# A change to a kernel

A Trainium2 kernel in raw Bass. Each change is traced through the code before it is run; then its result is given, and at the end why.

## The inputs

The reference program's inputs, by name, type and shape:

~~~text
L0_attn_x: float32 [1, 1024, 256]
L0_attn_wq: float32 [256, 2048]
L0_attn_w_down: float32 [256, 128]
L0_attn_w_up: float32 [128, 4096]
L0_attn_wo: float32 [2048, 256]
L0_ffn_router_w: float32 [64, 256]
L0_ffn_w1: float32 [64, 96, 256]
L0_ffn_v1: float32 [64, 96, 256]
L0_ffn_w2: float32 [64, 96, 256]
L0_c: float32 [1, 256]
L0_wmod: float32 [256, 1536]
L1_attn_ln_gamma: float32 [256]
L1_attn_ln_beta: float32 [256]
L1_attn_expand: float32 [1088, 256]
L1_attn_project: float32 [256, 512]
L1_attn_pos_mult: float32 []
L1_ffn_gate_w: float32 [8, 256]
L1_ffn_expert_wg: float32 [8, 352, 256]
L1_ffn_expert_wd: float32 [8, 256, 176]
L1_ffn_shared_wg: float32 [704, 256]
L1_ffn_shared_wd: float32 [256, 352]
L1_c: float32 [1, 256]
L1_wmod: float32 [256, 1536]
~~~

## The kernel

This version passes the check below. Parts that the changes do not touch are left out, as marked.

~~~python
from contextlib import ExitStack
import concourse.bass as bass
from concourse import mybir
F32 = mybir.dt.float32
F32R = mybir.dt.float32r
BF16 = mybir.dt.bfloat16
ALU = mybir.AluOpType
ACT = mybir.ActivationFunctionType
AX = mybir.AxisListType.X
P = 128
T = 1024
NT = T // P
D = 256
KD = D // P
H = 16
# ... lines 16 to 19 left out
E0, K0, F0, C0 = 64, 8, 96, 32
# ... lines 21 to 42 left out
def modulation(nc, src, cst, late, modv, s_col, x_res, load_sem, norm_sems, stats, mv):
    with ExitStack() as ctx:
        c_col = ctx.enter_context(nc.sbuf_tensor("c_col", [P, 2, KD], F32))
        s_wide = ctx.enter_context(nc.sbuf_tensor("s_wide", [P, KD, P], F32))
        wmod = ctx.enter_context(nc.sbuf_tensor("wmod", [P, KD, 6 * D], F32))
        gneg = ctx.enter_context(nc.sbuf_tensor("gneg", [P, 2, D], F32))
        gsign = ctx.enter_context(nc.sbuf_tensor("gsign", [P, 2, D], F32))
        ps = [ctx.enter_context(nc.psum_tensor(f"mod_ps{i}", [P, 512], F32)) for i in range(3)]
        c_loaded, wmod_loaded, const_loaded = (nc.alloc_semaphore(n) for n in ("c_loaded", "wmod_loaded", "const_loaded"))
        silu_done, wide_done, mod_ready, mod_copied, gate_step = (
            nc.alloc_semaphore(n) for n in ("silu_done", "wide_done", "mod_ready", "mod_copied", "gate_step"))
        with nc.Block() as block:
# ... lines 55 to 68 left out
            def _(act):
                act.wait_ge(c_loaded, 32)
                act.activation(s_col[:], c_col[:], ACT.Silu).then_inc(silu_done, 1)
            @block.tensor
            def _(pe):
                pe.wait_ge(wmod_loaded, 16)
                pe.wait_ge(wide_done, KD)
                for n in range(3):
                    for k in range(KD):
                        mm = pe.matmul(ps[n][:], s_wide[:, k, :], wmod[:, k, n * 512:(n + 1) * 512], start=(k == 0), stop=(k == KD - 1))
                    mm.then_inc(mod_ready, 1)
            @block.vector
            def _(dve):
                dve.wait_ge(silu_done, 1)
                for k in range(KD):
                    dve.tensor_copy(s_wide[:, k, :], s_col[:, 0, k:k + 1].to_broadcast([P, P])).then_inc(wide_done, 1)
                dve.wait_ge(load_sem, 16)
                for t in range(NT):
                    tile_stats(dve, norm_sems, norm_sems.norms, x_res[:, t, :], stats, mv, t)
                for n in range(3):
                    dve.wait_ge(mod_ready, n + 1)
                    dve.tensor_copy(modv[0][:, n * 512:(n + 1) * 512], ps[n][:]).then_inc(mod_copied, 1)
                dve.wait_ge(mod_copied, 3)
                finish_modulation(dve, modv[0][:].rearrange("p (a b d) -> p a b d", a=2, b=3), gneg, gsign, gate_step)
class NormSems:
# ... lines 94 to 100 stand in the diff
    dve.bn_aggr(mv[:, t, :], stats[:, t, :]).then_inc(sems.mv, 1)
def norm_tiles(nc, tag, sems, x, scale, shift, h, mv, eps_col, hT=None, ident=None, loads=None, next_stats=None):
    with ExitStack() as ctx:
        std = ctx.enter_context(nc.sbuf_tensor(f"{tag}_std", [P, NT], F32))
        rstd = ctx.enter_context(nc.sbuf_tensor(f"{tag}_rstd", [P, NT], F32))
        z = ctx.enter_context(nc.sbuf_tensor(f"{tag}_z", [P, NT, D], F32))
        ps = [ctx.enter_context(nc.psum_tensor(f"{tag}_ps{i}", [P, 512], F32)) for i in range(4)]
        norms, turns = sems.norms, sems.turns
        with nc.Block() as block:
            @block.sync
            def _(sp):
                if loads is not None:
                    loads(sp)
            @block.vector
            def _(dve):
# ... lines 116 to 124 stand in the diff
                    if next_stats is not None:
                        dve.wait_ge(sems.h, norms * NT + t + 1)
                        tile_stats(dve, sems, norms + 1, h[:, t, :], *next_stats, t)
            @block.scalar
            def _(act):
                act.activation(std[:], mv[:, :, 1], ACT.Sqrt, bias=eps_col[:]).then_inc(sems.std, 1)
                if hT is not None:
                    for t in range(NT):
                        act.wait_ge(sems.turned, turns + t + 1)
                        act.activation(hT[:, :, t * P:(t + 1) * P], ps[t % 4][:, 0:KD * P].rearrange("p (k c) -> p k c", k=KD),
                                       ACT.Copy).then_inc(sems.copied, 1)
            @block.tensor
            def _(pe):
                if hT is not None:
                    for t in range(NT):
                        pe.wait_ge(sems.h, norms * NT + t + 1)
                        if t >= 4:
                            pe.wait_ge(sems.copied, turns + t - 3)
                        for k in range(KD):
                            mm = pe.transpose(ps[t % 4][:, k * P:(k + 1) * P], h[:, t, k * P:(k + 1) * P], ident[:])
                        mm.then_inc(sems.turned, 1)
    sems.norms += 1
    sems.turns += NT if hT is not None else 0
def norm_turned(nc, tag, sems, x, scale, shift, hT, mv, ident, eps_col, loads=None):
    with ExitStack() as ctx:
        std = ctx.enter_context(nc.sbuf_tensor(f"{tag}_std", [P, NT], F32))
        rstd = ctx.enter_context(nc.sbuf_tensor(f"{tag}_rstd", [P, NT], F32))
        h = ctx.enter_context(nc.sbuf_tensor(f"{tag}_h", [P, NT, D], F32))
        cols = ctx.enter_context(nc.sbuf_tensor(f"{tag}_cols", [P, 2, KD], F32))
        ps = [[ctx.enter_context(nc.psum_tensor(f"{tag}_ps{k}{i}", [P, 512], F32)) for i in range(2)] for k in range(KD)]
        col_ps = ctx.enter_context(nc.psum_tensor(f"{tag}_col_ps", [P, 2, KD, P], F32))
        norms, turns, folded = sems.norms, sems.turns, sems.folded
        with nc.Block() as block:
            @block.sync
            def _(sp):
                if loads is not None:
                    loads(sp)
            @block.scalar
            def _(act):
                act.activation(std[:], mv[:, :, 1], ACT.Sqrt, bias=eps_col[:]).then_inc(sems.std, 1)
                act.wait_ge(sems.cols, 2 * folded + 2)
                for t in range(NT):
                    act.wait_ge(sems.turned, turns + t + 1)
                    act.activation(hT[:, 0, t * P:(t + 1) * P], ps[0][t % 2][:, 0:P], ACT.Identity, scale=cols[:, 0, 0:1],
                                   bias=cols[:, 1, 0:1]).then_inc(sems.copied, 1)
            @block.tensor
            def _(pe):
# ... lines 172 to 175 left out
                for t in range(NT):
                    pe.wait_ge(sems.h, norms * NT + t + 1)
                    if t >= 2:
                        pe.wait_ge(sems.copied, turns + t - 1)
                        pe.wait_ge(sems.copied_k1, folded * NT + t - 1)
                    for k in range(KD):
                        mm = pe.transpose(ps[k][t % 2][:, 0:P], h[:, t, k * P:(k + 1) * P], ident[:])
                    mm.then_inc(sems.turned, 1)
            @block.vector
            def _(dve):
                def fold(t):
                    dve.wait_ge(sems.turned, turns + t + 1)
                    dve.tensor_scalar(hT[:, 1, t * P:(t + 1) * P], ps[1][t % 2][:, 0:P], cols[:, 0, 1:2], cols[:, 1, 1:2],
# ... lines 189 to 197 stand in the diff
                    if t >= 2:
                        fold(t - 2)
                fold(NT - 2)
                fold(NT - 1)
    sems.norms += 1
    sems.turns += NT
    sems.folded += 1
def latent(nc, hT, ckvT, ckv, w_down, ident):
    with ExitStack() as ctx:
        ps = [ctx.enter_context(nc.psum_tensor(f"lat_ps{i}", [P, 512], F32)) for i in range(4)]
        lat_ready, lat_copied, turned, ckv_copied = (nc.alloc_semaphore("lat_" + n) for n in ("ready", "copied", "turned", "ckv_copied"))
        with nc.Block() as block:
            @block.tensor
            def _(pe):
                for c in range(2):
                    for k in range(KD):
                        mm = pe.matmul(ps[c][:], w_down[:, k, :], hT[:, k, c * 512:(c + 1) * 512], start=(k == 0), stop=(k == KD - 1))
                    mm.then_inc(lat_ready, 1)
                for c in range(2):
                    pe.wait_ge(lat_copied, c + 1)
                    for n in range(4):
                        mm = pe.transpose(ps[2 + c][:, n * P:(n + 1) * P], ckvT[:, (4 * c + n) * P:(4 * c + n + 1) * P], ident[:])
                    mm.then_inc(turned, 1)
            @block.vector
            def _(dve):
                for c in range(2):
                    dve.wait_ge(lat_ready, c + 1)
                    dve.tensor_copy(ckvT[:, c * 512:(c + 1) * 512], ps[c][:]).then_inc(lat_copied, 1)
            @block.scalar
            def _(act):
# ... lines 228 to 234 stand in the diff
        def ps(name):
            return ctx.enter_context(nc.psum_tensor(name, [P, 512], F32))
        w_qk = sb("w_qk", [P, KD + 1, DH])
        w_hi = [sb(f"w_hi{b}", [P, KD + 1, DH], F32R) for b in range(2)]
        w_lo = [sb(f"w_lo{b}", [P, KD + 1, DH], F32R) for b in range(2)]
        hT_hi, hT_lo = sb("hT_hi", [P, KD, T], F32R), sb("hT_lo", [P, KD, T], F32R)
# ... lines 241 to 247 stand in the diff
        probsT = [wv_t[:, b * NT:(b + 1) * NT, :] for b in range(2)]
        nmax, rowsum, rinv = sb("nmax", [P, 4]), sb("rowsum", [P, 4]), sb("rinv", [P, 4])
        s_ps = [ctx.enter_context(nc.psum_tensor(f"s_ps{b}", [P, 2, 512], F32)) for b in range(2)]
        t_ps, o_ps, pj_ps = [ps("t_ps0"), ps("t_ps1")], ps("o_ps"), ps("pj_ps")
        sems = []
        def sem(n):
            sems.append(nc.alloc_semaphore("a0_" + n))
            return sems[-1]
        w_ready = sem("w_ready")
# ... lines 257 to 284 left out
        def at(h, i, u):
# ... lines 286 to 304 left out
        with nc.Block() as block:
            @block.sync
            def _(sp):
                def load(h):
                    wait_pos(sp, w_split, h)
                    sp.dma_start(w_qk[:, 0:KD, :], wq_d[:, :, bass.ds(h * DH, DH)]).then_inc(w_ready, 16)
                    sp.dma_start(w_qk[:, KD, :], wk_d[:, bass.ds(h * DH, DH)]).then_inc(w_ready, 16)
                load(0)
                with sp.Fori(1, H) as h:
                    load(h)
# ... lines 315 to 386 left out
            def _(dve):
# ... lines 388 to 394 left out
                def step(h, i, u):
                    g = h * NT + i
                    h1, t1, _, _ = at(h, i - 1, u)
# ... lines 398 to 476 left out
            def _(pool):
# ... lines 478 to 480 left out
                def split_weights(h, u):
                    pool.wait_ge(w_hi_done, h + 1)
                    pool.tensor_tensor(w_lo[u][:], w_qk[:], w_hi[u][:], ALU.subtract).then_inc(w_split, 1)
                def split_qk(u, j, n):
                    pool.wait_ge(qk_hi_done, n + 1)
                    pool.tensor_tensor(qk_lo[u][:, j % 2, half(j)], rope_r[j % 2], qk_hi[u][:, j % 2, half(j)], ALU.subtract).then_inc(qk_split, 1)
                def step(h, i, u):
                    g = h * NT + i
                    h1, t1, _, _ = at(h, i - 1, u)
                    if real(h1):
# ... lines 491 to 493 left out
                        pool.tensor_scalar(p, p, rinv[:, t1 % 4:t1 % 4 + 1], 1.0, ALU.mult, ALU.mult).then_inc(norm_done, 1)
# ... lines 495 to 500 left out
                    if i == 2 and coming(h + 2):
                        split_weights(h + 2, u)
                split_weights(0, 0)
                pool.wait_ge(x_hi, 3)
                pool.tensor_tensor(hT_lo[:, :, half(2)], hT[:, :, half(2)], hT_hi[:, :, half(2)], ALU.subtract).then_inc(x_lo1, 1)
                split_weights(1, 1)
                for j in range(4):
                    rope_sum(j, j)
# ... lines 509 to 549 stand in the diff
                    dve.wait_ge(hi_done, t + 1)
# ... lines 551 to 556 stand in the diff
                split(2)
# ... lines 558 to 575 stand in the diff
        shifted, ex, marked = sb("r_shifted", [P, NT, E0]), sb("r_ex", [P, NT, E0]), sb("r_marked", [P, NT, E0])
        top = sb("r_top", [P, NT, K0])
        chosen, chosen_b = sb("r_chosen", [P, NT, E0]), sb("r_chosen_b", [P, NT, E0], BF16)
        off = sb("r_off", [P, NT, E0])
        wts, rest1, rest2 = sb("r_wts", [P, NT, E0]), sb("r_rest1", [P, NT, E0]), sb("r_rest2", [P, NT, E0])
        ps = [ctx.enter_context(nc.psum_tensor(f"r_ps{i}", [P, 512], F32)) for i in range(4)]
        (logits_ready, shifted_done, exp_done, step_done, chosen_done, pos_ready, place_done, turned, zeroed,
         pos_copied, wide_done, mod_ready, mod_copied) = (
            sem(n) for n in ("logits_ready", "shifted_done", "exp_done", "step_done", "chosen_done", "pos_ready",
                             "place_done", "turned", "zeroed", "pos_copied", "wide_done", "mod_ready", "mod_copied"))
        logits = ps[0][:].rearrange("p (n e) -> p n e", n=NT)
        pos = ps[1][:].rearrange("p (n e) -> p n e", n=NT)
        def piece(i):
            return info[:].rearrange("p n b j -> p (n b) j")[:, :, i:3 * EPB:3]
        def by_block(x):
            return x[:].rearrange("p n (b e) -> p (n b) e", e=EPB)
# ... lines 592 to 597 stand in the diff
                pe.wait_ge(loaded, 16 * 5)
                for n in range(NT):
                    for k in range(KD):
                        mm = pe.matmul(logits[:, n, :], hT[:, k, n * P:(n + 1) * P], rw[:, k, :], start=(k == 0), stop=(k == KD - 1))
                mm.then_inc(logits_ready, 1)
                pe.wait_ge(wide_done, KD)
                for n in range(3):
                    for k in range(KD):
                        mm = pe.matmul(mod_ps[n][:], s_wide[:, k, :], wmod[:, k, n * 512:(n + 1) * 512], start=(k == 0), stop=(k == KD - 1))
# ... lines 607 to 614 left out
                for n in range(NT):
                    mm = pe.transpose(ps[2 + n // 4][0:E0, (n % 4) * P:(n % 4 + 1) * P], place[:, n, :], ident[:])
                    if n % 4 == 3:
                        mm.then_inc(turned, 1)
            @block.scalar
            def _(act):
                for k in range(KD):
                    act.activation(s_wide[:, k, :], s_col[:, 1, k:k + 1].to_broadcast([P, P]), ACT.Copy).then_inc(wide_done, 1)
# ... lines 623 to 632 left out
            def _(pool):
                pool.memset(posT[:], 0.0).then_inc(zeroed, 1)
                pool.wait_ge(loaded, 16 * 5)
                pool.tensor_copy(info[:, :, :, 3 * EPB:INFO], tok_id[:].unsqueeze(2).to_broadcast([P, NT, NSB, 2])).then_inc(zeroed, 1)
# ... lines 637 to 669 left out
class ExpertLoads0:
    RING = 4
    def __init__(self, nc, ctx, src, ident):
        def sb(name, shape, dt=F32):
            return ctx.enter_context(nc.sbuf_tensor(name, shape, dt))
        self.src, self.ident = src, ident
        self.w_up = [sb(f"e_up{i}", [P, EPB, KD, 2 * F0]) for i in range(self.RING)]
        self.w_dn = [sb(f"e_dn{i}", [F0, EPB, D]) for i in range(self.RING)]
        self.sel, self.c_col = sb("e_sel", [P, NSB, P], BF16), sb("e_c", [P, 1])
        self.slot_c, self.own = sb("slot_c", [P, C0]), sb("e_own", [P, 3 * EPB])
        self.w_ready = [nc.alloc_semaphore(f"e0_w_ready{i}") for i in range(self.RING)]
        self.const_ready, self.y_ready = nc.alloc_semaphore("e0_const_ready"), nc.alloc_semaphore("e0_y_ready")
    def constants(self, sp):
        for dst, name in ((self.sel, "sel_b"), (self.c_col, "c_col"), (self.slot_c, "slot_c"), (self.own, "own_w")):
            sp.dma_start(dst[:], self.src[name]).then_inc(self.const_ready, 16)
# ... lines 685 to 688 left out
def experts0(nc, src, load, norm_sems, stats, mv, h_rows, place, info, slot_c, own, posT, mod1, gate, x_res):
    with ExitStack() as ctx:
        def sb(name, shape, dt=F32):
            return ctx.enter_context(nc.sbuf_tensor(name, shape, dt))
        def sem(n):
            return nc.alloc_semaphore("e0_" + n)
        w_up, w_dn, sel, c_col = load.w_up, load.w_dn, load.sel, load.c_col
        w_ready, const_ready, y_ready = load.w_ready, load.const_ready, load.y_ready
# ... lines 697 to 710 left out
        turn_ps = ctx.enter_context(nc.psum_tensor("e_turn_ps", [P, 512], F32))
# ... lines 712 to 723 left out
        def turns(b):
# ... lines 725 to 728 left out
            def _(sp):
                for b in range(load.RING, NSB):
                    load(sp, b, b % load.RING)
# ... lines 732 to 856 left out
            def _(pool):
                for m in range(NSB):
                    pool.wait_ge(number_done, m + 1)
                    wait_pos(pool, turned, m - 4 + AHEAD)
                    pool.indirect_dma_start(slots_x[m % 4][:], None, h_rows[:, :],
                                            bass.IndirectOffsetOnAxis(ap=number[:, m:m + 1], axis=0)).then_inc(x_loaded[m % 4], 16)
                for q in range(NT // 2):
                    pool.wait_ge(gated, q + 1)
                    x = x_res[:, 2 * q:2 * q + 2, :]
                    pool.tensor_tensor(x, x, part[:, q], ALU.add).then_inc(added, 1)
def project1(nc, w_loaded, pos_loaded, w, pm, hT, qT, kT, value, catT, bias, mask_b):
    VAL, PRE = EXP1 - D, EXP1
    with ExitStack() as ctx:
        def sb(name, shape, dt=F32):
            return ctx.enter_context(nc.sbuf_tensor(name, shape, dt))
        def sem(n):
            return nc.alloc_semaphore("p1_" + n)
# ... lines 874 to 876 left out
        ps = [ctx.enter_context(nc.psum_tensor(f"p1_ps{i}", [P, 512], F32)) for i in range(8)]
# ... lines 878 to 881 left out
        hi_done, lo_done, qk_hi = (sem(n) for n in ("hi_done", "lo_done", "qk_hi"))
        qk_ready, qk_copied, v_ready, v_gate, v_done, l_ready, l_gate, l_done = (
            sem(n) for n in ("qk_ready", "qk_copied", "v_ready", "v_gate", "v_done", "l_ready", "l_gate", "l_done"))
        with nc.Block() as block:
# ... lines 886 to 918 left out
            def _(act):
# ... lines 920 to 926 left out
                for j in range(2):
                    for c in range(2):
                        act.wait_ge(qk_ready, 2 * j + c + 1)
                        act.activation((kT if j else qT)[:, c * 512:(c + 1) * 512], ps[2 * j + c][0:3 * QK1, :], ACT.Copy,
                                       scale=1.0 if j else QK1 ** -0.5).then_inc(qk_hi, 1)
# ... lines 932 to 942 left out
            def _(pool):
                pool.wait_ge(hi_done, 1)
                pool.tensor_tensor(w_lo[:], w_v, w_hi[:], ALU.subtract).then_inc(lo_done, 1)
# ... lines 946 to 976 left out
        def sb(name, shape, dt=F32):
            return ctx.enter_context(nc.sbuf_tensor(name, shape, dt))
# ... lines 979 to 982 left out
        probs = [sb(f"probs1_{i}", [P, T]) for i in range(3)]
        probsT = [sb(f"probs1T{i}", [P, NT, P]) for i in range(2)]
        nmax, rowsum, rinv = sb("nmax1", [P, NT]), sb("rowsum1", [P, NT]), sb("rinv1", [P, NT])
# ... lines 986 to 990 left out
        w_loaded, s_ready, biased, max_done, exp_done, recip_done, norm_done, pv_done, o_copied, y_ready, y_step, added = (
            sem(n) for n in ("w_loaded", "s_ready", "biased", "max_done", "exp_done", "recip_done", "norm_done", "pv_done",
                             "o_copied", "y_ready", "y_step", "added"))
# ... lines 994 to 1002 left out
            def _(sp):
                sp.dma_start(proj[:], src["project_t"]).then_inc(w_loaded, 16)
                for b in range(2):
                    weights.load(sp, b, b)
# ... lines 1007 to 1093 left out
            def _(pool):
                for i in range(NT):
                    pool.wait_ge(recip_done, i + 1)
                    p = probs[i % 3][:, 0:(i + 1) * P]
                    pool.tensor_scalar(p, p, rinv[:, i:i + 1], 1.0, ALU.mult, ALU.mult).then_inc(norm_done, 1)
                for b in range(2):
                    pool.wait_ge(weights.ready[b], 32)
                    weights.split_up(pool, b, b)
def route1(nc, loaded, rw, hT, combT_hi, combT_lo, h_hi, h_lo, ident):
    with ExitStack() as ctx:
        def sb(name, shape, dt=F32):
            return ctx.enter_context(nc.sbuf_tensor(name, shape, dt))
        comb = sb("comb", [P, NT, NE1])
        one_t = sb("one_t", [P, E1])
        nmax, total, inv, best2, above_n, wsum = (sb(f"r1_{n}", [P, NT]) for n in ("nmax", "total", "inv", "second", "above_n", "wsum"))
        shifted, prob, above, equal, rank, ok, wts = (sb(f"r1_{n}", [P, NT, E1]) for n in
                                                      ("shifted", "prob", "above", "equal", "rank", "ok", "wts"))
        top = sb("r1_top", [P, NT, 8])
        ps = ctx.enter_context(nc.psum_tensor("r1_ps", [P, 512], F32))
        turn_ps = [ctx.enter_context(nc.psum_tensor(f"r1_turn_ps{i}", [P, 512], F32)) for i in range(2)]
        logits_ready, shifted_done, exp_done, step_done, split_done, comb_done, comb_turned, comb_hi, comb_lo = (
            nc.alloc_semaphore("r1_" + n) for n in ("logits_ready", "shifted_done", "exp_done", "step_done", "split_done", "comb_done", "comb_turned", "comb_hi", "comb_lo"))
        comb_zeroed = nc.alloc_semaphore("r1_comb_zeroed")
        logits = ps[:, 0:NT * E1].rearrange("p (n e) -> p n e", n=NT)
        def wide(col):
# ... lines 1119 to 1133 left out
            def _(act):
                act.activation(h_hi[:], hT[:], ACT.Copy).then_inc(split_done, 1)
                act.wait_ge(shifted_done, 1)
                act.activation(prob[:], shifted[:], ACT.Exp).then_inc(exp_done, 1)
                for j in range(2):
                    act.wait_ge(comb_turned, j + 1)
                    act.wait_ge(comb_zeroed, 2)
                    act.activation(combT_hi[0:NE1, j * 512:(j + 1) * 512], turn_ps[j][0:NE1, :], ACT.Copy).then_inc(comb_hi, 1)
            @block.gpsimd
            def _(pool):
                pool.memset(combT_hi[:].bitcast(F32), 0.0).then_inc(comb_zeroed, 1)
                pool.memset(combT_lo[:].bitcast(F32), 0.0).then_inc(comb_zeroed, 1)
                pool.wait_ge(split_done, 1)
                pool.tensor_tensor(h_lo[:], hT[:], h_hi[:], ALU.subtract).then_inc(split_done, 1)
# ... lines 1148 to 1185 left out
class ExpertWeights1:
    def __init__(self, nc, ctx, src):
        def sb(name, shape, dt=F32):
            return [ctx.enter_context(nc.sbuf_tensor(f"{name}{i}", shape, dt)) for i in range(2)]
        self.src = src
        self.wu, self.wd = sb("wu", [P, WU1]), sb("wd", [P, D])
        self.wu_hi, self.wu_lo, self.wd_hi, self.wd_lo = (
            sb(n, shape, F32R) for n, shape in (("wu_hi", [P, WU1]), ("wu_lo", [P, WU1]), ("wd_hi", [P, D]), ("wd_lo", [P, D])))
        self.ready = [nc.alloc_semaphore(f"w1_ready{i}") for i in range(2)]
        self.up_hi, self.up_split, self.dn_split = (nc.alloc_semaphore("w1_" + n) for n in ("up_hi", "up_split", "dn_split"))
    def load(self, sp, c, b):
        wait_pos(sp, self.up_split, c - 1)
        sp.dma_start(self.wu[b][:], self.src["w_up1"][:, bass.ds(c, 1)].rearrange("p a i -> p (a i)")).then_inc(self.ready[b], 16)
        wait_pos(sp, self.dn_split, c - 1)
        sp.dma_start(self.wd[b][:], self.src["w_dn1"][:, bass.ds(c, 1)].rearrange("p a d -> p (a d)")).then_inc(self.ready[b], 16)
# ... lines 1201 to 1204 left out
def experts1(nc, weights, h_hi, h_lo, combT_hi, combT_lo, gate, x_res, out):
    with ExitStack() as ctx:
        def sb(name, shape, dt=F32):
            return ctx.enter_context(nc.sbuf_tensor(name, shape, dt))
        def sem(n):
            return nc.alloc_semaphore("e1_" + n)
# ... lines 1211 to 1218 left out
        dn_hi, gate_ready, lin_ready, wt_ready, sil_done, glu_done, act_done, hi_done, lo_done, dn_done, gated, added = (
# ... lines 1220 to 1233 left out
        with nc.Block() as block:
            @block.sync
            def _(sp):
                with sp.Fori(1, NC1 // 2) as pair:
                    for b in range(2):
                        weights.load(sp, 2 * pair + b, b)
                rows = out.rearrange("o (n p) d -> p (o n) d", p=P)
                for q in (0, 2, 1, 3):
                    sp.wait_ge(added if q < 2 else added_late, q % 2 + 1)
                    sp.dma_start(rows[:, 2 * q:2 * q + 2, :], x_res[:, 2 * q:2 * q + 2, :]).then_inc(stored, 16)
                sp.wait_ge(stored, 16 * NT // 2)
# ... lines 1245 to 1265 left out
            def _(pe):
# ... lines 1267 to 1272 left out
                def step(c, b):
# ... lines 1274 to 1286 left out
                    if real(c - 1):
                        first, last = isinstance(c, int) and c == 1, isinstance(c, int) and c == NC1
# ... lines 1289 to 1298 left out
            def _(act):
                def step(c, b):
                    if not real(c):
                        return
                    for q in range(UNITS + 1):
# ... lines 1304 to 1308 left out
                        if q >= 1:
                            act.wait_ge(act_done, n)
                            wait_pos(act, dn_done, c - 1)
                            act.activation(a_hi[b][:, (q - 1) * W:q * W], act_w[(q - 1) % 2][:], ACT.Copy).then_inc(hi_done, 1)
                steps(act, step)
            @block.vector
            def _(dve):
                def step(c, b):
                    if not real(c):
                        return
                    for q in range(UNITS + 1):
                        n = UNITS * c + q
                        if q < UNITS:
# ... lines 1322 to 1324 left out
                            dve.tensor_tensor(glu[q % 2][:], sil[q % 2][:], bank(b, q, 1)[:], ALU.mult).then_inc(glu_done, 1)
                        if q >= 1:
                            cols = slice((q - 1) * W, q * W)
                            dve.wait_ge(hi_done, n)
                            dve.tensor_tensor(a_lo[b][:, cols], act_w[(q - 1) % 2][:], a_hi[b][:, cols], ALU.subtract).then_inc(lo_done, 1)
                        if q < UNITS:
                            dve.wait_ge(glu_done, n + 1)
                            dve.wait_ge(wt_ready, n + 1)
                            wait_pos(dve, lo_done, n - 1)
                            dve.tensor_tensor(act_w[q % 2][:], glu[q % 2][:], bank(b, q, 2)[:], ALU.mult).then_inc(act_done, 1)
                steps(dve, step)
                dve.wait_ge(dn_done, NC1)
                for q in range(NT // 2):
                    dve.tensor_tensor(part[:, q], sum_ps[:, q], gate.unsqueeze(1).to_broadcast([P, 2, D]), ALU.mult).then_inc(gated, 1)
                dve.wait_ge(gated, NT // 2)
# ... lines 1340 to 1374 stand in the diff
        def sb(name, shape, dt=F32):
            return ctx.enter_context(nc.sbuf_tensor(name, shape, dt))
        weights = ExpertWeights1(nc, ctx, src)
        layer1(nc, src, norm_sems, stats, mv, x_res, row, ident, mask_b, eps_col, weights)
        if stop < 4:
            return
        h_hi, h_lo = sb("h3_hi", [P, KD, T], F32R), sb("h3_lo", [P, KD, T], F32R)
        combT_hi, combT_lo = sb("combT_hi", [P, T], F32R), sb("combT_lo", [P, T], F32R)
        rw = sb("rw1", [P, KD, E1])
        with nc.sbuf_tensor("h3T", [P, KD, T], F32) as hT:
            rw_loaded = nc.alloc_semaphore("r1_loaded")
            norm_turned(nc, "ln4", norm_sems, x_res, row(1, 4), row(1, 3), hT, mv, ident, eps_col,
                        lambda sp: sp.dma_start(rw[:], src["gate_t"]).then_inc(rw_loaded, 16))
            route1(nc, rw_loaded, rw, hT, combT_hi, combT_lo, h_hi, h_lo, ident)
        experts1(nc, weights, h_hi, h_lo, combT_hi, combT_lo, row(1, 5), x_res, out)
def layer1(nc, src, norm_sems, stats, mv, x_res, row, ident, mask_b, eps_col, weights):
    with ExitStack() as ctx:
        def sb(name, shape, dt=F32):
            return ctx.enter_context(nc.sbuf_tensor(name, shape, dt))
        rows = sb("ln_rows", [P, 2, D])
        hm, hT, mv2 = sb("hm", [P, NT, D]), sb("h2T", [P, KD, T]), sb("mv2", [P, NT, 2])
        qT, kT, value, catT = sb("q1T", [3 * QK1, T], F32R), sb("k1T", [3 * QK1, T], F32R), sb("value", [P, NT, D]), sb("catT", [P, 4, T])
        bias = sb("bias", [P, T])
        w, pm = sb("expand", [P, KD, 6 * QK1 + 2 * EXP1]), sb("pm", [P, 1])
        rows_loaded, w_loaded, pos_loaded = (nc.alloc_semaphore("p1_" + n) for n in ("rows_loaded", "w_loaded", "pos_loaded"))
        def load_rows(sp):
# ... lines 1401 to 1404 left out
            sp.dma_start(bias[:], src["rel"]).then_inc(pos_loaded, 16)
            sp.wait_ge(rows_loaded, 32)
        norm_tiles(nc, "ln2", norm_sems, x_res, row(1, 1), row(1, 0), hm, mv, eps_col, loads=load_rows, next_stats=(stats, mv2))
        norm_turned(nc, "ln3", norm_sems, hm, rows[:, 0, :], rows[:, 1, :], hT, mv2, ident, eps_col)
        project1(nc, w_loaded, pos_loaded, w, pm, hT, qT, kT, value, catT, bias, mask_b)
        attend1(nc, src, weights, norm_sems, stats, mv, qT, kT, value, catT, bias, hm, row(1, 2), x_res, ident)
# ... lines 1411 to 1413 left out
        def _(sp):
            sp.dma_start(out.rearrange("o (n p) d -> p (o n) d", p=P), x[:]).then_inc(stored, 16)
            sp.wait_ge(stored, 16)
def build(nc, src, out, stop=99):
    with ExitStack() as ctx:
        def sb(name, shape, dt=F32):
            return ctx.enter_context(nc.sbuf_tensor(name, shape, dt))
        x_res = sb("x_res", [P, NT, D])
        modv = [sb("modv0", [P, 6 * D])]
        ident, ident_b = sb("ident", [P, P]), sb("ident_b", [P, P], BF16)
        mask_b = sb("mask_b", [P, P], BF16)
        eps_col = sb("eps_col", [P, 1])
        s_col = sb("s_col", [P, 2, KD])
        stats, mv = sb("stats", [P, NT, 6]), sb("mv", [P, NT, 2])
        x_loaded = nc.alloc_semaphore("x_loaded")
        norm_sems = NormSems(nc)
# ... lines 1430 to 1444 stand in the diff
                modulation(nc, src, consts + [(w_down[:], "w_down_p")],
                           [(wo[:], "wo_p", late_loaded), (wv_t[:], "wv_t", late_loaded), (mask_w[:], "mask_w", rope_loaded), (rope[:], "rope", rope_loaded)],
# ... lines 1447 to 1457 stand in the diff
    import numpy as np
    a = {k: np.ascontiguousarray(v) for k, v in inputs.items()}
    f32 = np.float32
    wq = a["L0_attn_wq"].reshape(D, H, DH // 2, 2).transpose(0, 1, 3, 2).reshape(D, H * DH)
    wup = a["L0_attn_w_up"].reshape(P, H, 2, DH)
    wk = wup[:, :, 0].reshape(P, H, DH // 2, 2).transpose(0, 1, 3, 2).reshape(P, H * DH)
    inv_freq = (1.0 / 10000.0 ** (np.arange(0, DH, 2, dtype=f32) / f32(DH))).astype(f32)
    ang = np.arange(T, dtype=f32)[:, None] * inv_freq[None, :]
    cos, sin = np.cos(ang).astype(f32), np.sin(ang).astype(f32)
    table = np.stack([np.concatenate([cos.T, cos.T]), np.concatenate([sin.T, -sin.T])], axis=1)
# ... lines 1468 to 1480 left out
    out |= {
        "router_t": a["L0_ffn_router_w"].reshape(E0, KD, P).transpose(2, 1, 0),
        "ones_b": np.ones((P, P)).astype(bf), "before_b": upper.astype(bf),
        "slot_c": np.tile(np.arange(C0, dtype=f32), (P, 1)),
# ... lines 1485 to 1509 left out
def kernel(**inputs):
# ... lines 1511 to 1515 left out
    src = {n: nc.dram_tensor(f"in_{n}", a.shape, _mybir.dt.from_np(a.dtype), kind="ExternalInput").ap() for n, a in arrays.items()}
# ... lines 1517 to 1520 left out
~~~

## The check

Each version is built for the chip and then run in the instruction-level simulator with its race detector on. The run must end, and the outputs must be finite and agree with the reference within bounds. A version can fail by a data race, a semaphore race, a deadlock, NaN or inf, wrong values, a read of memory that it has not written, or a refusal by the build. The simulator fills memory that was never written with NaN and refuses most reads of bytes that still belong to an earlier tile.

## Change 1, to the kernel above

~~~diff
--- before.py
+++ after.py
@@ -94,7 +94,7 @@
     def __init__(self, nc):
         self.stats, self.mv, self.std, self.rstd, self.z, self.h, self.turned, self.copied, self.copied_k1, self.cols = (
             nc.alloc_semaphore("ln_" + n) for n in ("stats", "mv", "std", "rstd", "z", "h", "turned", "copied", "copied_k1", "cols"))
-        self.norms = self.turns = self.folded = 0
+        self.norms = self.turns = self.folded = self.tiled = 0
 def tile_stats(dve, sems, norm, x_t, stats, mv, t):
     dve.bn_stats(stats[:, t, :], x_t).then_inc(sems.stats, 1)
     dve.wait_ge(sems.stats, norm * NT + t + 1)
@@ -116,9 +116,9 @@
                 for t in range(NT):
                     dve.scalar_tensor_tensor(z[:, t, :], x[:, t, :], mv[:, t, 0:1], scale, ALU.subtract, ALU.mult).then_inc(sems.z, 1)
                     if t == 1:
-                        dve.wait_ge(sems.std, norms + 1)
+                        dve.wait_ge(sems.std, norms - sems.tiled + 1)
                         dve.reciprocal(rstd[:], std[:]).then_inc(sems.rstd, 1)
-                dve.wait_ge(sems.rstd, norms + 1)
+                dve.wait_ge(sems.rstd, norms - sems.tiled + 1)
                 for t in range(NT):
                     dve.wait_ge(sems.z, (norms - sems.folded) * NT + t + 1)
                     dve.scalar_tensor_tensor(h[:, t, :], z[:, t, :], rstd[:, t:t + 1], shift, ALU.mult, ALU.add).then_inc(sems.h, 1)
@@ -189,9 +189,9 @@
                                       ALU.mult, ALU.add).then_inc(sems.copied_k1, 1)
                 dve.wait_ge(sems.cols, 2 * folded + 1)
                 dve.tensor_copy(cols[:], col_ps[:, :, :, 0]).then_inc(sems.cols, 1)
-                dve.wait_ge(sems.std, norms + 1)
+                dve.wait_ge(sems.std, norms - sems.tiled + 1)
                 dve.reciprocal(rstd[:], std[:]).then_inc(sems.rstd, 1)
-                dve.wait_ge(sems.rstd, norms + 1)
+                dve.wait_ge(sems.rstd, norms - sems.tiled + 1)
                 dve.wait_ge(sems.cols, 2 * folded + 2)
                 for t in range(NT):
                     dve.tensor_scalar(h[:, t, :], x[:, t, :], mv[:, t, 0:1], rstd[:, t:t + 1], ALU.subtract, ALU.mult).then_inc(sems.h, 1)
@@ -228,7 +228,7 @@
                 for c in range(2):
                     act.wait_ge(turned, c + 1)
                     act.activation(ckv[:, 4 * c:4 * c + 4, :], ps[2 + c][:].rearrange("p (n l) -> p n l", n=4), ACT.Copy).then_inc(ckv_copied, 1)
-def attention0(nc, src, hT, ckvT, ckv, outT, wv_t, wo, late_loaded, rope, rope_loaded, ident, mask_w):
+def attention0(nc, src, hT, ckvT, ckv, outT, wv_t, wo, late_loaded, rope, rope_loaded, ident, mask_w, wide):
     with ExitStack() as ctx:
         def sb(name, shape, dt=F32):
             return ctx.enter_context(nc.sbuf_tensor(name, shape, dt))
@@ -241,7 +241,7 @@
         ckvT_hi, ckvT_lo = sb("ckvT_hi", [P, T], F32R), sb("ckvT_lo", [P, T], F32R)
         qk_hi = [sb(f"qk_hi{b}", [P, 2, T], F32R) for b in range(2)]
         qk_lo = [sb(f"qk_lo{b}", [P, 2, T], F32R) for b in range(2)]
-        probs = [sb(f"probs{b}", [P, (5 + b) * P]) for b in range(4)]
+        probs = [wide[:, at * P:(at + 5 + b) * P] for b, at in enumerate((0, 5, 11, 18))]
         rope_a = [hT[:, 0, b * 512:(b + 1) * 512] for b in range(2)]
         rope_b = [hT[:, 1, b * 512:(b + 1) * 512] for b in range(2)]
         rope_r = [ckvT[:, b * 512:(b + 1) * 512] for b in range(2)]
@@ -509,41 +509,81 @@
                     split_qk(0, j, j)
                 steps(pool, step)
     return sems
-def output0(nc, done_sems, norm_sems, stats, mv, outT, wo, gate, x_res):
+class Routing:
+    def __init__(self, sb, tok_T, table, wide):
+        self.hT, self.h = tok_T, table[:].rearrange("p a (n d) -> p (a n) d", d=D)
+        self.wmod = wide[:, 0:KD * 6 * D].rearrange("p (k n) -> p k n", k=KD)
+        self.rw, self.tok_id = sb("rw", [P, KD, E0]), sb("tok_id", [P, NT, 2], BF16)
+        self.ones_b, self.before_b = sb("ones_b", [P, P], BF16), sb("before_b", [P, P], BF16)
+def output0(nc, src, done_sems, norm_sems, stats, mv, outT, wo, gate, x_res, scale, shift, routing, ident, eps_col):
     with ExitStack() as ctx:
         wo_hi, wo_lo = (ctx.enter_context(nc.sbuf_tensor(f"wo_{n}", [P, H, D], F32R)) for n in ("hi", "lo"))
         o_hi, o_lo = ([ctx.enter_context(nc.sbuf_tensor(f"o_{n}{i}", [P, H, P], F32R)) for i in range(2)] for n in ("hi", "lo"))
         part = [ctx.enter_context(nc.sbuf_tensor(f"wo_part{i}", [P, D], F32)) for i in range(2)]
+        z = [ctx.enter_context(nc.sbuf_tensor(f"wo_z{i}", [P, D], F32)) for i in range(2)]
+        std, rstd = (ctx.enter_context(nc.sbuf_tensor(f"wo_{n}", [P, NT], F32)) for n in ("std", "rstd"))
         ps = [ctx.enter_context(nc.psum_tensor(f"wo_ps{i}", [P, 512], F32)) for i in range(2)]
-        y_ready, gated, added, hi_done, lo_done = (nc.alloc_semaphore("wo_" + n) for n in ("ready", "gated", "added", "hi_done", "lo_done"))
+        turn_ps = [ctx.enter_context(nc.psum_tensor(f"wo_turn_ps{i}", [P, 512], F32)) for i in range(4)]
+        y_ready, gated, added, hi_done, lo_done, std_done, rstd_done, z_done = (
+            nc.alloc_semaphore("wo_" + n) for n in ("ready", "gated", "added", "hi_done", "lo_done", "std_done", "rstd_done", "z_done"))
+        loaded, h_stored = nc.alloc_semaphore("r0_loaded"), nc.alloc_semaphore("r0_h_stored")
+        routing.loaded, routing.h_stored = loaded, h_stored
+        routing.h_rows = nc.dram_tensor("h1_rows", (T, D), F32).ap()
+        norms, turns, h, hT = norm_sems.norms, norm_sems.turns, routing.h, routing.hT
         def tile(t):
             return outT[:, :, t * P:(t + 1) * P]
         with nc.Block() as block:
+            @block.sync
+            def _(sp):
+                for dst, name in ((routing.rw, "router_t"), (routing.ones_b, "ones_b"), (routing.before_b, "before_b"),
+                                  (routing.tok_id, "tok_id"), (routing.wmod, "wmod1_p")):
+                    sp.dma_start(dst[:], src[name]).then_inc(loaded, 16)
+                for t in range(NT):
+                    sp.wait_ge(norm_sems.h, norms * NT + t + 1)
+                    sp.dma_start(routing.h_rows[t * P:(t + 1) * P, :], h[:, t, :]).then_inc(h_stored, 16)
             @block.gpsimd
             def _(pool):
                 nc.clear_and_free_semaphores(done_sems)
             @block.scalar
             def _(act):
                 act.activation(wo_hi[:], wo[:], ACT.Copy).then_inc(hi_done, 1)
-                for t in range(1, NT):
+                for t in range(1, NT + 3):
                     if t >= 3:
-                        act.wait_ge(y_ready, t - 1)
-                    act.activation(o_hi[t % 2][:], tile(t), ACT.Copy).then_inc(hi_done, 1)
+                        act.wait_ge(norm_sems.turned, turns + t - 2)
+                        act.activation(hT[:, :, (t - 3) * P:(t - 2) * P], turn_ps[(t - 3) % 4][:, 0:KD * P].rearrange("p (k c) -> p k c", k=KD),
+                                       ACT.Copy).then_inc(norm_sems.copied, 1)
+                    if t < NT:
+                        if t >= 3:
+                            act.wait_ge(y_ready, t - 1)
+                        act.activation(o_hi[t % 2][:], tile(t), ACT.Copy).then_inc(hi_done, 1)
+                    if 2 <= t < NT + 2:
+                        act.wait_ge(norm_sems.mv, norms * NT + t - 1)
+                        act.activation(std[:, t - 2:t - 1], mv[:, t - 2, 1:2], ACT.Sqrt, bias=eps_col[:]).then_inc(std_done, 1)
             @block.tensor
             def _(pe):
+                def turn(t):
+                    pe.wait_ge(norm_sems.h, norms * NT + t + 1)
+                    if t >= 4:
+                        pe.wait_ge(norm_sems.copied, turns + t - 3)
+                    for k in range(KD):
+                        mm = pe.transpose(turn_ps[t % 4][:, k * P:(k + 1) * P], h[:, t, k * P:(k + 1) * P], ident[:])
+                    mm.then_inc(norm_sems.turned, 1)
                 for t in range(NT):
                     if t >= 1:
                         pe.wait_ge(lo_done, t + 1)
                     if t >= 2:
                         pe.wait_ge(gated, t - 1)
-                    for h in range(H):
+                    for hd in range(H):
                         if t == 0:
-                            mm = pe.matmul(ps[0][:, 0:D], outT[:, h, 0:P], wo[:, h, :], start=(h == 0), stop=(h == H - 1))
+                            mm = pe.matmul(ps[0][:, 0:D], outT[:, hd, 0:P], wo[:, hd, :], start=(hd == 0), stop=(hd == H - 1))
                             continue
                         for n, (o, w) in enumerate(((o_hi, wo_hi), (o_hi, wo_lo), (o_lo, wo_hi))):
-                            mm = pe.matmul(ps[t % 2][:, 0:D], o[t % 2][:, h, :], w[:, h, :],
-                                           start=(h == 0 and n == 0), stop=(h == H - 1 and n == 2))
+                            mm = pe.matmul(ps[t % 2][:, 0:D], o[t % 2][:, hd, :], w[:, hd, :],
+                                           start=(hd == 0 and n == 0), stop=(hd == H - 1 and n == 2))
                     mm.then_inc(y_ready, 1)
+                    if t >= 1:
+                        turn(t - 1)
+                turn(NT - 1)
             @block.vector
             def _(dve):
                 def split(t):
@@ -551,6 +591,14 @@
                     if t >= 3:
                         dve.wait_ge(y_ready, t - 1)
                     dve.tensor_tensor(o_lo[t % 2][:], tile(t), o_hi[t % 2][:], ALU.subtract).then_inc(lo_done, 1)
+                def norm(t):
+                    dve.wait_ge(norm_sems.mv, norms * NT + t + 1)
+                    dve.scalar_tensor_tensor(z[t % 2][:], x_res[:, t, :], mv[:, t, 0:1], scale, ALU.subtract, ALU.mult).then_inc(z_done, 1)
+                    dve.wait_ge(std_done, t + 1)
+                    dve.reciprocal(rstd[:, t:t + 1], std[:, t:t + 1]).then_inc(rstd_done, 1)
+                    dve.wait_ge(rstd_done, t + 1)
+                    dve.wait_ge(z_done, t + 1)
+                    dve.scalar_tensor_tensor(h[:, t, :], z[t % 2][:], rstd[:, t:t + 1], shift, ALU.mult, ALU.add).then_inc(norm_sems.h, 1)
                 dve.wait_ge(hi_done, 1)
                 dve.tensor_tensor(wo_lo[:], wo[:], wo_hi[:], ALU.subtract).then_inc(lo_done, 1)
                 split(1)
@@ -558,18 +606,24 @@
                 for t in range(NT):
                     dve.wait_ge(y_ready, t + 1)
                     dve.tensor_tensor(part[t % 2][:], ps[t % 2][:, 0:D], gate, ALU.mult).then_inc(gated, 1)
-                    if 3 <= t + 2 < NT:
-                        split(t + 2)
                     dve.wait_ge(gated, t + 1)
                     dve.tensor_tensor(x_res[:, t, :], x_res[:, t, :], part[t % 2][:], ALU.add).then_inc(added, 1)
                     dve.wait_ge(added, t + 1)
-                    tile_stats(dve, norm_sems, norm_sems.norms, x_res[:, t, :], stats, mv, t)
-def route0(nc, loaded, rw, ones_b, before_b, tok_id, wmod, s_col, mod1, hT, h_stored, info, place, posT, ident):
+                    tile_stats(dve, norm_sems, norms, x_res[:, t, :], stats, mv, t)
+                    if 3 <= t + 2 < NT:
+                        split(t + 2)
+                    norm(t)
+    norm_sems.norms += 1
+    norm_sems.tiled += 1
+    norm_sems.turns += NT
+def route0(nc, load, routing, s_col, mod1, info, place, posT, ident):
     with ExitStack() as ctx:
         def sb(name, shape, dt=F32):
             return ctx.enter_context(nc.sbuf_tensor(name, shape, dt))
         def sem(n):
             return nc.alloc_semaphore("r0_" + n)
+        rw, ones_b, before_b, tok_id, wmod = routing.rw, routing.ones_b, routing.before_b, routing.tok_id, routing.wmod
+        hT, loaded, h_stored = routing.hT, routing.loaded, routing.h_stored
         s_wide = sb("s_wide1", [P, KD, P])
         mod_ps = [ctx.enter_context(nc.psum_tensor(f"mod1_ps{i}", [P, 512], F32)) for i in range(3)]
         nmax, total, inv = sb("r_nmax", [P, NT]), sb("r_total", [P, NT]), sb("r_inv", [P, NT])
@@ -592,6 +646,9 @@
         with nc.Block() as block:
             @block.sync
             def _(sp):
+                load.constants(sp)
+                for b in range(load.RING):
+                    load(sp, b, b)
                 sp.wait_ge(h_stored, 16 * NT)
             @block.tensor
             def _(pe):
@@ -1340,35 +1397,15 @@
                 for q in range(2, NT // 2):
                     x = x_res[:, 2 * q:2 * q + 2, :]
                     dve.tensor_tensor(x, x, part[:, q], ALU.add).then_inc(added_late, 1)
-def rest(nc, src, norm_sems, stats, mv, x_res, row, modv, s_col, ident, mask_b, eps_col, out, stop):
+def rest(nc, src, norm_sems, stats, mv, x_res, row, modv, s_col, ident, mask_b, eps_col, out, stop, routing):
     with ExitStack() as ctx:
         def sb(name, shape, dt=F32):
             return ctx.enter_context(nc.sbuf_tensor(name, shape, dt))
         posT = sb("posT", [P, T], BF16)
         place, info = sb("place", [P, NT, E0]), sb("info", [P, NT, NSB, INFO], BF16)
         load = ExpertLoads0(nc, ctx, src, ident)
-        h_rows = nc.dram_tensor("h1_rows", (T, D), F32).ap()
-        with ExitStack() as routing:
-            h = routing.enter_context(nc.sbuf_tensor("h1", [P, NT, D], F32))
-            hT = routing.enter_context(nc.sbuf_tensor("h1T", [P, KD, T], F32))
-            rw = routing.enter_context(nc.sbuf_tensor("rw", [P, KD, E0], F32))
-            ones_b, before_b = (routing.enter_context(nc.sbuf_tensor(n, [P, P], BF16)) for n in ("ones_b", "before_b"))
-            tok_id = routing.enter_context(nc.sbuf_tensor("tok_id", [P, NT, 2], BF16))
-            wmod = routing.enter_context(nc.sbuf_tensor("wmod1", [P, KD, 6 * D], F32))
-            loaded, h_stored = nc.alloc_semaphore("r0_loaded"), nc.alloc_semaphore("r0_h_stored")
-            norms = norm_sems.norms
-            def loads(sp):
-                for dst, name in ((rw, "router_t"), (ones_b, "ones_b"), (before_b, "before_b"), (tok_id, "tok_id"), (wmod, "wmod1_p")):
-                    sp.dma_start(dst[:], src[name]).then_inc(loaded, 16)
-                load.constants(sp)
-                for t in range(NT):
-                    sp.wait_ge(norm_sems.h, norms * NT + t + 1)
-                    sp.dma_start(h_rows[t * P:(t + 1) * P, :], h[:, t, :]).then_inc(h_stored, 16)
-                for b in range(load.RING):
-                    load(sp, b, b)
-            norm_tiles(nc, "ln1", norm_sems, x_res, row(0, 4), row(0, 3), h, mv, eps_col, hT, ident, loads)
-            route0(nc, loaded, rw, ones_b, before_b, tok_id, wmod, s_col, modv[1][:], hT, h_stored, info, place, posT, ident)
-        experts0(nc, src, load, norm_sems, stats, mv, h_rows, place, info, load.slot_c, load.own, posT, modv[1][:], row(0, 5), x_res)
+        route0(nc, load, routing, s_col, modv[1][:], info, place, posT, ident)
+        experts0(nc, src, load, norm_sems, stats, mv, routing.h_rows, place, info, load.slot_c, load.own, posT, modv[1][:], row(0, 5), x_res)
     if stop < 3:
         return
     with ExitStack() as ctx:
@@ -1430,15 +1467,17 @@
         def row(l, j):
             return modv[l][:, j * D:(j + 1) * D]
         consts = [(ident[:], "ident"), (ident_b[:], "ident_b"), (mask_b[:], "mask_b"), (eps_col[:], "eps")]
+        tok_T, table = sb("tok_T", [P, KD, T]), sb("table", [P, 2, T])
+        wide = sb("wide", [P, 26 * P])
+        routing = Routing(sb, tok_T, table, wide)
         with ExitStack() as inner:
             outT = inner.enter_context(nc.sbuf_tensor("outT", [P, H, T], F32))
             wo = inner.enter_context(nc.sbuf_tensor("wo", [P, H, D], F32))
             late_loaded, rope_loaded = nc.alloc_semaphore("late_loaded"), nc.alloc_semaphore("rope_loaded")
             with ExitStack() as first:
                 mask_w = first.enter_context(nc.sbuf_tensor("mask_w", [P, T], BF16))
-                rope = first.enter_context(nc.sbuf_tensor("rope", [P, 2, T], F32))
+                rope, hT = table, tok_T
                 w_down = first.enter_context(nc.sbuf_tensor("w_down", [P, KD, P], F32))
-                hT = first.enter_context(nc.sbuf_tensor("hT", [P, KD, T], F32))
                 ckvT = first.enter_context(nc.sbuf_tensor("ckvT", [P, T], F32))
                 ckv = first.enter_context(nc.sbuf_tensor("ckv", [P, NT, P], F32))
                 wv_t = first.enter_context(nc.sbuf_tensor("wv_t", [P, H, P], F32))
@@ -1447,11 +1486,11 @@
                            modv, s_col, x_res, x_loaded, norm_sems, stats, mv)
                 norm_turned(nc, "ln0", norm_sems, x_res, row(0, 1), row(0, 0), hT, mv, ident, eps_col)
                 latent(nc, hT, ckvT, ckv, w_down, ident)
-                done_sems = attention0(nc, src, hT, ckvT, ckv, outT, wv_t, wo, late_loaded, rope, rope_loaded, ident, mask_w)
-            output0(nc, done_sems, norm_sems, stats, mv, outT, wo, row(0, 2), x_res)
+                done_sems = attention0(nc, src, hT, ckvT, ckv, outT, wv_t, wo, late_loaded, rope, rope_loaded, ident, mask_w, wide)
+            output0(nc, src, done_sems, norm_sems, stats, mv, outT, wo, row(0, 2), x_res, row(0, 4), row(0, 3), routing, ident, eps_col)
         if stop > 1:
             modv.append(sb("modv1", [P, 6 * D]))
-            rest(nc, src, norm_sems, stats, mv, x_res, row, modv, s_col, ident, mask_b, eps_col, out, stop)
+            rest(nc, src, norm_sems, stats, mv, x_res, row, modv, s_col, ident, mask_b, eps_col, out, stop, routing)
         if stop < 4:
             store(nc, x_res, out)
 def laid_out(inputs):
~~~

### Trace

1. The diff, hunk by hunk.
 - `NormSems` gains `tiled`, starting at 0.
 - In `norm_tiles` and `norm_turned`, the waits on `sems.std` and `sems.rstd` become `norms - sems.tiled + 1`.
 - `attention0` takes `wide`; `probs` become four slices of it.
 - `Routing` names `hT`, `h`, `wmod`, `rw`, `tok_id`, `ones_b` and `before_b`.
 - `output0` gains routing DMAs, a per-tile norm with its own `std_done`, `rstd_done`, `z_done`, four `turn_ps` banks, and transposes into `hT`. It raises `norms`, `tiled` and `turns`.
 - `route0` takes its tensors from `routing`, and its SP block issues the constants and ring loads.
 - `rest` drops its `norm_tiles("ln1")` call and the old tensors.
 - `build` allocates `tok_T`, `table` and `wide` outside the inner scope.

2. Slices of `wide`. Starts are 0, 5, 11, 18 with widths 5, 6, 7, 8 tiles, so the ends are 5, 11, 18, 26. They meet without overlap and fill `26 * P` = 3328 columns. `wmod` uses `KD * 6 * D` = 3072 columns, within 3328. It is loaded in `output0`, after the block of `attention0` that uses `probs`. `table` holds rope until then, and 2 x 1024 columns equal NT x D = 2048. These shapes close.

3. Does SBUF still hold everything in attention0? The tensors `hT`, `rope` and `probs` only moved. New bytes per partition are `rw` 512, `ones_b` 256, `before_b` 256 and `tok_id` 32, in all 1056. The total, taking DH = 128:
 - outer: 8192 + 6144 + 512 + 256 + 256 + 4 + 16 + 192 + 64 = 15636;
 - `outT`, `wo`: 65536 + 16384 = 81920, running 97556;
 - `mask_w`, `w_down`, `ckvT`, `ckv`, `wv_t`: 2048 + 1024 + 4096 + 4096 + 8192 = 19456, running 117012;
 - `table`, `tok_T`, `wide`: 8192 + 8192 + 13312 = 29696, running 146708;
 - weights 1536 + 3072 + 3072 = 7680, then `hT_hi`/`hT_lo` 16384, `ckvT_hi`/`lo` 8192, `qk_hi`/`qk_lo` 32768, running 211732;
 - small columns 48 and the new 1056: 212836.
 The Trainium skill's SBUF page gives 224 KiB less 16 KiB of scratch, 212992 bytes. This fits by 156 bytes, or 64 if the seven small tensors are padded to 32 bytes. DH and lines 257 to 284 are left out, so a refusal is possible but not shown.

4. Space in output0: 64 KiB + 16 + 32 + 32 for the `outT`, `wo` and split tensors, 4 for `part` and `z`, 14 for `x_res` and `modv0`, and about 31 for the new outer tensors and the constants, near 193 KiB. It fits. PSUM holds 2 + 4 banks of 8. Later phases carry these outer tensors too, but their totals cannot be formed.

5. The per-tile norm, at t = 0. `norms` is 1 after ln0. The Vector engine adds into `x_res`, waits `added >= 1`, and runs `tile_stats`. That ends with `bn_aggr(...).then_inc(sems.mv, 1)`. ACT at its t = 2 waits `norm_sems.mv >= 8 + 1`. Ln0's eight `mv` increments came in `modulation`, so this is the ninth, and it is met. ACT then writes `std[:, 0:1]` and raises `std_done` to 1. Vector waits `std_done >= 1`, `rstd_done >= 1` and `z_done >= 1` before writing `h[:, 0, :]`.

6. Can ACT and Vector wait in a circle? At ACT t = 3: `turned >= turns + 1`, which PE raises in `turn(0)` after its t = 1 matmuls. Those need `lo_done >= 2` from `split(1)`, issued before the loop, and `turn(0)` needs `h` of tile 0, which follows ACT's t = 2. Then ACT waits `y_ready >= 2`, also raised at PE t = 1, and copies `o_hi` for tile 3. Vector's `split(3)` in trip 1 waits `hi_done >= 4`: `wo_hi`, tiles 1, 2 and 3, met. Middle trip t = 5: ACT waits `turned` for tile 2, raised after PE's matmuls of tile 3, which need `split(3)`. That is satisfied. At the last trips, ACT t = 9 makes std 7, and `turn(7)` follows `h` of tile 7; ACT t = 10 drains it. No cycle.

7. Reuse of `z` and `turn_ps`. `z[t % 2]` is rewritten at t = 2, while tile 0's reader finished: PE or any wait on Vector? Vector's trip-2 `y_ready >= 3` follows PE's `turn(0)`, which waited on `norm_sems.h` for tile 0. The reader is therefore complete. `turn_ps[0]` is rewritten at tile 4 after `copied >= turns + 1`. Both close.

8. DMA rows: SP waits `norm_sems.h >= 8 + t + 1` and stores `h`; `route0` ends its SP stream with `wait_ge(h_stored, 16 * NT)`, and `experts0` gathers later. The five `loaded` increments total 80, matching `16 * 5`. `load.constants` and the ring loads moved with their own semaphores. This holds.

9. Shared counters after ln1. The old ln1 raised `std`, `rstd`, `z`, `h`, `turned` and `copied` in `NormSems`. The new code raises `norm_sems.h`, `turned` and `copied`, so those stay in step with `norms` and `turns`. For `std` and `rstd`, ln2 has `norms` = 2 and `tiled` = 1, giving a target of 2. Ln0 raised each once and ln2 raises each once, so 2 is reached.

10. Is `z` corrected the same way? The line in `norm_tiles` remains `dve.wait_ge(sems.z, (norms - sems.folded) * NT + t + 1)`. Before the change, ln1 had `norms` = 1, `folded` = 1, so targets 1 to 8; ln2 had `norms` = 2, so 9 to 16, with ln1's eight increments already there. After the change, `output0` increments local `z_done`, never `sems.z`, and `norm_turned` does not raise `z` either. At ln2, `norms` = 2 and `folded` = 1, since `output0` raises only `norms`, `tiled` and `turns`.

11. Ln2 by hand. The first loop issues eight `scalar_tensor_tensor(...).then_inc(sems.z, 1)`, so `z` goes from 0 to 8. The second loop, t = 0, waits `z >= (2 - 1) * 8 + 0 + 1` = 9. No later `z` increment stands ahead of the wait on any printed engine. `sems.h` is never raised, and the Vector stream stays there.

12. The strongest finding is the ln2 wait for 9 against a total of 8. It is met on every schedule once layer 1 begins. The narrow space total in attention0 would come earlier if hidden tensors exceeded it, but the printed bytes fit. The expected first failure is a hang of the Vector engine in ln2.

Verdict before the run: it deadlocks (chance of passing: 3 in 100).

### Result

The version was refused by the build.

~~~text
AssertionError: ran out of SBUF while allocating tensor nmax (dt.float32[128, 4]); need 16B, have 0B (base=229344, top=229344)
  line 1557, in kernel: build(nc, src, out)
  line 1489, in build: done_sems = attention0(nc, src, hT, ckvT, ckv, outT, wv_t, wo, late_loaded, rope, rope_loaded, ident, mask_w, wide)
  line 249, in attention0: nmax, rowsum, rinv = sb("nmax", [P, 4]), sb("rowsum", [P, 4]), sb("rinv", [P, 4])
  line 234, in sb: return ctx.enter_context(nc.sbuf_tensor(name, shape, dt))
~~~

## Trying a fix

The build finds 0 bytes free where `nmax` needs 16. Step 3 counted 212788 bytes before `nmax`; with `eps_col` and `s_col` padded to 32 bytes that is 212832. Base 229344 less 16384 of scratch leaves 212960, so 128 more are taken, likely by built-in constants. The small columns, padded, want 96. `Routing` set this off: its `sb` calls for `rw`, `tok_id`, `ones_b` and `before_b` keep 1056 bytes through `attention0`. A repair must free at least 96. `wmod` ends at column 3072 of 3328 in `wide`, whose tail is idle once `probs` is dead, and `rw` needs 128 columns there, 512 bytes, with no dtype change. Steps 10 and 11 also hold: ln2 waits `sems.z` for 9 against 8, so `tiled` must be subtracted there too.

~~~diff
--- before.py
+++ after.py
@@ -121,5 +121,5 @@
                 dve.wait_ge(sems.rstd, norms - sems.tiled + 1)
                 for t in range(NT):
-                    dve.wait_ge(sems.z, (norms - sems.folded) * NT + t + 1)
+                    dve.wait_ge(sems.z, (norms - sems.folded - sems.tiled) * NT + t + 1)
                     dve.scalar_tensor_tensor(h[:, t, :], z[:, t, :], rstd[:, t:t + 1], shift, ALU.mult, ALU.add).then_inc(sems.h, 1)
                     if next_stats is not None:
@@ -514,5 +514,6 @@
         self.hT, self.h = tok_T, table[:].rearrange("p a (n d) -> p (a n) d", d=D)
         self.wmod = wide[:, 0:KD * 6 * D].rearrange("p (k n) -> p k n", k=KD)
-        self.rw, self.tok_id = sb("rw", [P, KD, E0]), sb("tok_id", [P, NT, 2], BF16)
+        self.rw = wide[:, KD * 6 * D:KD * 6 * D + KD * E0].rearrange("p (k e) -> p k e", k=KD)
+        self.tok_id = sb("tok_id", [P, NT, 2], BF16)
         self.ones_b, self.before_b = sb("ones_b", [P, P], BF16), sb("before_b", [P, P], BF16)
 def output0(nc, src, done_sems, norm_sems, stats, mv, outT, wo, gate, x_res, scale, shift, routing, ident, eps_col):
~~~

Moving `rw` frees 512 bytes, and the three columns take 96, leaving 416 for anything hidden in attention0. The new `rw` ends at column 3200, beside `wmod`, and both are loaded only after the attention block. Ln2 now waits `z` for 1 to 8. The main risk is space in later phases: `tok_T`, `table` and `wide` hold 29696 bytes through `experts0` and layer 1, whose tensors are partly left out. A hidden race in output0 weighs less. Chance of passing: 77 in 100.

The patched version passed the check.

The run confirms that the two edits together satisfy the build and the simulator. Neither was tested alone, and the patched version was not run on a chip. The patch cures both faults: `rw` no longer takes space of its own, and ln2 waits for counts that arrive. It adds no wait. It gives up only the separate storage of `rw`, so `wide` now keeps both `rw` and `wmod`.

## Why change 1 failed

An SBUF tensor holds its bytes from its allocation until its scope closes, whether or not anything uses it, so a tensor allocated outside counts against the fullest phase inside. The code's scopes give that rule, and the message gives the real limit. Before the change the four routing tensors were allocated in `rest`, after the scopes of `attention0` and `outT` had closed.

The second fault follows from the wait rule: a wait for at least a count passes only if that many increments arrive. Before the change ln1 raised `sems.z` eight times. Now `output0` raises `norms` but uses its own `z_done`, so its norm must be subtracted from the target.

On a chip. The build refuses this version, so no program exists and nothing reaches a chip.

The trace in hindsight. Step 3 went wrong. It added the right tensors but concluded "This fits by 156 bytes, or 64", taking 224 KiB less 16 KiB as exactly what the allocator gives. That is the skill page's figure, marked there with ≈; the message, read with the printed sum and DH = 128, leaves 212832 for the printed tensors, which is 160 less. A margin of 64 to 156 bytes on an approximate limit could not support "the printed bytes fit" in step 12. The printed sum showed the danger before the run; the exact shortfall needed the allocator's figures.

Steps 9 to 11 found the second fault. The build stopped first, so that hang was not run, and step 12 was wrong to name it as the expected first failure. In the patched version the ln2 targets are 1 to 8.

To carry over. When a change lengthens the life of tensors across the fullest phase, compare the bytes added there with the room left, and do not take a fit as shown when the margin is smaller than the doubt in the limit and in the tensors not counted.
